# A change to a kernel

A Trainium2 kernel in Tile for eight cores. Each change is traced through the code before it is run; then its result is given, and at the end why.

## The inputs

From the reference program:

~~~python
kernel_name = 'mk_seq_postln_d1_jaxref_r4_3b8f8a'
~~~

The reference program's inputs, by name, type and shape, before any split over the cores:

~~~text
L0_attn_hidden_states: bfloat16 [8, 512, 512]
L0_attn_in_proj_w: bfloat16 [2048, 512]
L0_attn_conv_w: bfloat16 [1024, 4]
L0_attn_conv_b: bfloat16 [1024]
L0_attn_x_proj_w: bfloat16 [64, 1024]
L0_attn_dt_proj_w: bfloat16 [1024, 32]
L0_attn_dt_proj_b: bfloat16 [1024]
L0_attn_A_log: bfloat16 [1024, 16]
L0_attn_D: bfloat16 [1024]
L0_attn_out_proj_w: bfloat16 [512, 1024]
L0_ffn_gate_w: bfloat16 [8, 512]
L0_ffn_expert_w: bfloat16 [8, 512, 512]
L0_ffn_expert_b: bfloat16 [8, 512]
~~~

## The kernel

This version passes the check below.

~~~python
from concourse import mybir
import concourse.bass as bass
F32 = mybir.dt.float32
BF = mybir.dt.bfloat16
FH = mybir.dt.float16
AF = mybir.ActivationFunctionType
ALU = mybir.AluOpType
AX = ("core_a", "core_b", "hbm")
T = 128
NCH = 4
M = 8
NS = 16
NG = NCH * M * 4
def input_shard_spec():
    return {
        "L0_attn_hidden_states": (AX, None, None),
        "L0_ffn_expert_w": (AX, None, None),
        "L0_attn_out_proj_w": (None, AX),
    }
def kernel(tc, ins, outs):
    nc = tc.nc
    PS = bass.MemoryType.PSUM
    g = {k.split("_", 2)[2] if k.startswith("L0_attn") or k.startswith("L0_ffn") else k: v for k, v in ins.items()}
    hid, w_in, conv_w, conv_b = g["hidden_states"], g["in_proj_w"], g["conv_w"], g["conv_b"]
    w_x, w_dt, b_dt, A_log, D_, w_o = g["x_proj_w"], g["dt_proj_w"], g["dt_proj_b"], g["A_log"], g["D"], g["out_proj_w"]
    gate_w, ew, eb = g["gate_w"], g["expert_w"], g["expert_b"]
    out = outs[0]
    groups = [list(range(8))]
    from contextlib import ExitStack
    with ExitStack() as st:
        pool = lambda name, bufs, **k: st.enter_context(tc.tile_pool(name=name, bufs=bufs, **k))
        cst = pool("cst", 1)
        stg = pool("stg", 2)
        wk = pool("wk", 2)
        wk1 = pool("wk1", 1)
        wk3 = pool("wk3", 3)
        dr = pool("dr", 2, space=bass.MemoryType.DRAM)
        pA = pool("pA", 2, space=PS)
        pB = pool("pB", 2, space=PS)
        pY = pool("pY", 1, space=PS)
        pM = pool("pM", 3, space=PS)
        st.enter_context(tc.manual_schedule(engines=None))
        x_sb = cst.tile([128, NCH, 512], BF, name="x_sb")
        ident = cst.tile([128, 128], BF, name="ident")
        identh = cst.tile([128, 128], FH, name="identh")
        ones = cst.tile([128, T], BF, name="ones")
        cw16 = cst.tile([128, M, 5], BF, name="cw16")
        cw = cst.tile([128, M, 5], F32, name="cw")
        smallw = wk3.tile([128, 2048], BF, name="h")
        xpn = smallw[:, 0:1024]
        dtn = smallw[:, 1024:2048].rearrange("p (m k) -> p m k", m=M)
        al = cst.tile([128, M, NS], BF, name="al")
        A32 = cst.tile([128, M, NS], F32, name="A32")
        D16 = cst.tile([128, M], BF, name="D16")
        gwn = wk.tile([128, 512], BF, name="te")
        ebp = cst.tile([128, 512], BF, name="ebp")
        bias1 = cst.tile([128, 1], F32, name="bias1")
        g16 = cst.tile([128, 128], BF, name="g16")
        wT = cst.tile([128, 4, 2048], BF, name="wT")
        wall = cst.tile([128, 8, 5, 512], BF, name="wall")
        Dw = cst.tile([128, M, 5, 128], BF, name="Dw")
        DA = cst.tile([128, M, NS, 128], BF, name="DA")
        DD = cst.tile([128, M, 128], BF, name="DD")
        xpT = cst.tile([128, M, 128], BF, name="xpT")
        dtT = cst.tile([128, 1024], BF, name="dtT")
        gwT = cst.tile([128, 4, 128], BF, name="gwT")
        hl = cst.tile([128, M, NS], BF, name="hl")
        NDA = 4
        dAb = [cst.tile([128, 4, T], F32, name=f"dA{i}") for i in range(NDA)]
        py4 = pY.tile([128, 4, T], F32, name="py4")
        wxs = stg.tile([128, 8, 512], BF, name="stg")
        wzs = stg.tile([128, 8, 512], BF, name="stg")
        nc.sync.dma_start(out=x_sb[:, 0, :], in_=hid[0, 0:128, :])
        for i in range(2):
            nc.sync.dma_start(out=wxs[:, 4 * i:4 * i + 4, :], in_=w_in[512 * i:512 * i + 512, :].rearrange("(m p) k -> p m k", p=128))
        nc.scalar.dma_start(out=cw16[:, :, 0:4], in_=conv_w[:, :].rearrange("(m p) k -> p m k", p=128))
        nc.scalar.dma_start(out=cw16[:, :, 4:5], in_=conv_b[:].rearrange("(m p o) -> p m o", p=128, o=1))
        nc.scalar.dma_start(out=al[:], in_=A_log[:, :].rearrange("(m p) n -> p m n", p=128))
        nc.gpsimd.memset(ident[:], 1.0)
        nc.gpsimd.affine_select(out=ident[:], in_=ident[:], pattern=[[-1, 128]], compare_op=ALU.is_equal, fill=0.0, base=0, channel_multiplier=1)
        nc.gpsimd.memset(smallw[:], 0.0)
        nc.gpsimd.memset(bias1[:], 1.0)
        nc.gpsimd.affine_select(out=bias1[:], in_=bias1[:], pattern=[[0, 1]], compare_op=ALU.is_equal, fill=0.0, base=-32, channel_multiplier=1)
        nc.gpsimd.memset(gwn[:], 0.0)
        nc.gpsimd.memset(ones[:], 1.0)
        nc.gpsimd.tensor_copy(identh[:], ident[:])
        for i in range(NDA):
            nc.gpsimd.memset(dAb[i][:, :, 0:1], 0.0)
        nc.scalar.dma_start(out=xpn[0:32, :], in_=w_x[0:32, :])
        nc.scalar.dma_start(out=xpn[64:80, :], in_=w_x[48:64, :])
        nc.scalar.dma_start(out=xpn[96:112, :], in_=w_x[32:48, :])
        nc.scalar.dma_start(out=dtn[:, :, 0:32], in_=w_dt[:, :].rearrange("(m p) k -> p m k", p=128))
        nc.scalar.dma_start(out=dtn[:, :, 32:33], in_=b_dt[:].rearrange("(m p o) -> p m o", p=128, o=1))
        nc.sync.dma_start(out=D16[:], in_=D_[:].rearrange("(m p) -> p m", p=128))
        for i in range(2):
            nc.sync.dma_start(out=wzs[:, 4 * i:4 * i + 4, :], in_=w_in[1024 + 512 * i:1536 + 512 * i, :].rearrange("(m p) k -> p m k", p=128))
        nc.sync.dma_start(out=x_sb[:, 1:4, :], in_=hid[0, 128:512, :].rearrange("(c p) k -> p c k", p=128))
        nc.sync.dma_start(out=gwn[0:8, :], in_=gate_w[:, :])
        alt = [0]
        def pmt(dt=F32, shape=(4, 128)):
            if wide[0]:
                alt[0] = (alt[0] + 1) % 7
                p, nm = [(pM, "pm"), (pA, "pa"), (pM, "pm"), (pB, "pb"), (pM, "pm"), (pA, "pa"), (pB, "pb")][alt[0]]
                return p.tile([128, *shape], dt, name=nm)
            return pM.tile([128, *shape], dt, name="pm")
        wide = [True]
        def acopy(d, s):
            nc.scalar.copy(d, s)
        def vcopy(d, s):
            nc.vector.tensor_copy(d, s)
        def transpose4(dst, srcs, ev, dt=BF):
            p = pmt(dt)
            for j, s in enumerate(srcs):
                nc.tensor.transpose(p[:, j, :], s, (ident if dt == BF else identh)[:])
            ev(dst, p[:])
        def load_exp_ln():
            nc.scalar.add_instruction(mybir.InstLoadActFuncSet(name=nc.get_next_instruction_name(), act_func_set_id=6, engine=mybir.EngineType.Activation))
        def prep_w(half, m, ev):
            src = wzs if half else wxs
            mm = half * 8 + m
            transpose4(wT[:, :, mm * 128:(mm + 1) * 128], [src[:, m, kt * 128:(kt + 1) * 128] for kt in range(4)], ev)
        def prep_Dw(hf):
            for m in range(hf * 4, hf * 4 + 4):
                for k in range(5):
                    nc.vector.tensor_scalar(out=Dw[:, m, k, :], in0=ident[:], scalar1=cw[:, m, k:k + 1], scalar2=None, op0=ALU.mult)
        def prep_xpT(hf, ev):
            transpose4(xpT[:, hf * 4:hf * 4 + 4, :], [xpn[:, (hf * 4 + j) * 128:(hf * 4 + j + 1) * 128] for j in range(4)], ev)
        def prep_dtT(hf, ev):
            transpose4(dtT[:, hf * 512:(hf + 1) * 512].rearrange("p (j d) -> p j d", j=4), [dtn[:, hf * 4 + j, :] for j in range(4)], ev)
        def prep_DA_v(m):
            for n in range(NS):
                nc.vector.tensor_scalar(out=DA[:, m, n, :], in0=ident[:], scalar1=A32[:, m, n:n + 1], scalar2=None, op0=ALU.mult)
        def prep_DA_p(m):
            nc.gpsimd.tensor_tensor(out=DA[:, m], in0=ident[:].unsqueeze(1).to_broadcast([128, NS, 128]),
                                    in1=A32[:, m].unsqueeze(2).to_broadcast([128, NS, 128]), op=ALU.mult)
        def prep_DD():
            nc.gpsimd.tensor_tensor(out=DD[:], in0=ident[:].unsqueeze(1).to_broadcast([128, M, 128]),
                                    in1=D16[:].unsqueeze(2).to_broadcast([128, M, 128]), op=ALU.mult)
        own = {}
        def own_load():
            own["n"] = stg.tile([128, 8, 512], BF, name="stg")
            nc.sync.dma_start(out=own["n"][:, 0:4, :], in_=ew[0].rearrange("(a p) k -> p a k", p=128))
            nc.sync.dma_start(out=own["n"][:, 4, :].rearrange("p (a k) -> p a k", a=4), in_=w_o[:, :].rearrange("(a p) k -> p a k", p=128))
            nc.sync.dma_start(out=ebp[0:8, :], in_=eb[:, :])
            own["t"] = stg.tile([128, 8, 512], BF, name="stg")
        def own_T(i):
            n, t = own["n"], own["t"]
            if i < 4:
                srcs = [n[:, a, i * 128:(i + 1) * 128] for a in range(4)]
            else:
                srcs = [n[:, 4, a * 128:(a + 1) * 128] for a in range(4)]
            transpose4(t[:, i, :].rearrange("p (a o) -> p a o", a=4), srcs, acopy)
        def own_send():
            with tc.collective(replica_groups=groups, shared_outs=[wall[:]], sems=1) as cc:
                (recv,) = cc.sems
                inc = cc.remote_dma_broadcast_einops(wall[:], own["t"][:, 0:5, :], remote_sem=recv, repeat="R p a f -> S p R a f")
                cc.wait_inc(recv, inc, acquire=[wall[:]])
        def prep_gate():
            transpose4(gwT[:], [gwn[:, kt * 128:(kt + 1) * 128] for kt in range(4)], acopy)
        S = [dict() for _ in range(NCH)]
        def pro_xT(c):
            s = S[c]
            s["xT"] = wk1.tile([128, 4, T], BF, name="xT")
            transpose4(s["xT"][:], [x_sb[:, c, kt * 128:(kt + 1) * 128] for kt in range(4)], acopy)
            s["xin"] = wk.tile([128, M, 3 + T], FH, name="xin")
            if c == 0:
                nc.gpsimd.memset(s["xin"][:, :, 0:3], 0.0)
            else:
                nc.gpsimd.tensor_copy(s["xin"][:, :, 0:3], S[c - 1]["xin"][:, :, T:T + 3])
        def mm_w(c, p, j, m):
            for kt in range(4):
                nc.tensor.matmul(p[:, j, :], wT[:, kt, m * 128:(m + 1) * 128], S[c]["xT"][:, kt, :], start=(kt == 0), stop=(kt == 3))
        def pro_in(c, i, ev=acopy):
            s = S[c]
            if i % 2 == 0:
                s["pin"] = pmt()
            p = s["pin"]
            for j in (2 * (i % 2), 2 * (i % 2) + 1):
                mm_w(c, p, j, (i // 2) * 4 + j)
            if i % 2:
                hf = i // 2
                ev(s["xin"][:, hf * 4:hf * 4 + 4, 3:3 + T], p[:])
        def pro_conv(c, i):
            s = S[c]
            if i % 2 == 0:
                s["pc", i // 2] = pmt()
            p = s["pc", i // 2]
            for j in (2 * (i % 2), 2 * (i % 2) + 1):
                m = (i // 2) * 4 + j
                for k in range(4):
                    nc.tensor.matmul(p[:, j, :], Dw[:, m, k, :], s["xin"][:, m, k:k + T], start=(k == 0), stop=False)
                nc.tensor.matmul(p[:, j, :], Dw[:, m, 4, :], ones[:], start=False, stop=True)
        def pro_z(c, i):
            s = S[c]
            if i % 2 == 0:
                s["pz", i // 2] = pmt()
            for j in (2 * (i % 2), 2 * (i % 2) + 1):
                mm_w(c, s["pz", i // 2], j, 8 + (i // 2) * 4 + j)
        def silu_x(c, hf):
            s = S[c]
            if hf == 0:
                s["xc"] = wk.tile([128, M, T], FH, name="xc")
            nc.scalar.activation(s["xc"][:, hf * 4:hf * 4 + 4, :], s["pc", hf][:], AF.Silu)
        def silu_z(c, hf):
            s = S[c]
            if hf == 0:
                s["sz"] = wk.tile([128, M, T], FH, name="sz")
            nc.scalar.activation(s["sz"][:, hf * 4:hf * 4 + 4, :], s["pz", hf][:], AF.Silu)
        def pro_silu(c):
            silu_x(c, 0)
            silu_x(c, 1)
            pro_z(c, 2)
            pro_z(c, 3)
            silu_z(c, 0)
            silu_z(c, 1)
            load_exp_ln()
        def pro_xp(c):
            s = S[c]
            xc = s["xc"]
            p = pmt(F32, (512,))
            for m in range(M):
                nc.tensor.matmul(p[:, 0:T], xpT[:, m, :], xc[:, m, :], start=(m == 0), stop=(m == M - 1))
            for m in range(M):
                nc.tensor.matmul(p[:, T:T + NS], xc[:, m, :], xpT[:, m, 96:112], start=(m == 0), stop=(m == M - 1))
            s["dtC"] = wk.tile([128, T], BF, name="dtC")
            nc.scalar.activation(s["dtC"][:], p[:, 0:T], AF.Identity, bias=bias1[:])
            s["BT"] = wk.tile([128, NS], F32, name="BT")
            nc.scalar.copy(s["BT"][:], p[:, T:T + NS])
            cd = dr.tile([NS, T], BF, name="cd")
            nc.sync.dma_start(out=cd[:], in_=s["dtC"][64:80, :])
            s["Cb"] = wk.tile([128, NS, T], BF, name="Cb")
            nc.sync.dma_start(out=s["Cb"][:], in_=cd[:].partition_broadcast(128))
        def pro_Bd(c, q):
            s = S[c]
            if q == 0:
                s["Bd"] = wk.tile([128, NS, T], BF, name="Bd")
            if c == 0:
                for n in range(4 * q, 4 * q + 4):
                    nc.vector.tensor_scalar(out=s["Bd"][:, n, :], in0=ident[:], scalar1=s["BT"][:, n:n + 1], scalar2=None, op0=ALU.mult)
            else:
                nc.gpsimd.tensor_tensor(out=s["Bd"][:, 4 * q:4 * q + 4, :], in0=ident[:].unsqueeze(1).to_broadcast([128, 4, 128]),
                                        in1=s["BT"][:, 4 * q:4 * q + 4].unsqueeze(2).to_broadcast([128, 4, 128]), op=ALU.mult)
        def pro_dt(c, hf):
            s = S[c]
            if hf == 0:
                s["dl"] = wk.tile([128, M, T], BF, name="dl")
            p = pmt()
            for j in range(4):
                m = hf * 4 + j
                nc.tensor.matmul(p[:, j, :], dtT[:, m * 128:(m + 1) * 128], s["dtC"][:], start=True, stop=True)
            a = wk.tile([128, 4, T], F32, name="spa")
            nc.scalar.activation(a[:], p[:], AF.Abs)
            nc.scalar.activation(a[:], a[:], AF.Exp, scale=-1.0)
            nc.scalar.activation(a[:], a[:], AF.Ln, bias=1.0)
            s["spp", hf] = (p, a)
        def pro_sp(c, hf):
            s = S[c]
            p, a = s["spp", hf]
            sl = slice(hf * 4, hf * 4 + 4)
            nc.vector.scalar_tensor_tensor(out=s["dl"][:, sl, :], in0=p[:], scalar=0.0, in1=a[:], op0=ALU.max, op1=ALU.add)
            u = wk.tile([128, 4, T], BF, name="u")
            nc.vector.tensor_tensor(out=u[:], in0=s["dl"][:, sl, :], in1=s["xc"][:, sl, :], op=ALU.mult)
            s["u", hf] = u
        def pro_u(c, hf):
            s = S[c]
            if hf == 0:
                s["uT"] = wk.tile([128, 1024], BF, name="uT")
            transpose4(s["uT"][:, hf * 512:(hf + 1) * 512].rearrange("p (j d) -> p j d", j=4), [s["u", hf][:, j, :] for j in range(4)], acopy)
        def pro_da0(c):
            s = S[c]
            e = wk1.tile([128, M, NS], F32, name="e0")
            nc.gpsimd.tensor_tensor(out=e[:], in0=A32[:], in1=s["dl"][:, :, 0:1].to_broadcast([128, M, NS]), op=ALU.mult)
            s["da0"] = wk1.tile([128, M, NS], F32, name="da0")
            nc.scalar.activation(s["da0"][:], e[:], AF.Exp)
        gt = {}
        def g_pa(G):
            c, m, q = G // 32, (G // 4) % 8, G % 4
            s = S[c]
            pa = pA.tile([128, 4, T], F32, name="pa")
            for j in range(4):
                nc.tensor.matmul(pa[:, j, :], DA[:, m, 4 * q + j, :], s["dl"][:, m, :], start=True, stop=True)
            s["pa", m, q] = pa
        def g_exp(G):
            c, m, q = G // 32, (G // 4) % 8, G % 4
            dA = dAb[G % NDA]
            nc.scalar.activation(dA[:, :, 1:], S[c]["pa", m, q][:, :, 1:], AF.Exp)
        def g_pb(G):
            c, m, q = G // 32, (G // 4) % 8, G % 4
            s = S[c]
            pb = pB.tile([128, 4, T], F32, name="pb")
            nc.tensor.matmul(pb[:].rearrange("p a t -> p (a t)"), s["uT"][:, m * 128:(m + 1) * 128],
                             s["Bd"][:, 4 * q:4 * q + 4, :].rearrange("p a t -> p (a t)"), start=True, stop=(c == 0))
            if c > 0:
                nc.tensor.matmul(pb[:, :, 0], ident[:], gt[c, m][:, 4 * q:4 * q + 4], start=False, stop=True)
            s["pb", m, q] = pb
        def g_gt(c, m):
            if 0 < c < NCH:
                gt[c, m] = wk.tile([128, NS], BF, name="gt")
                nc.gpsimd.tensor_tensor(out=gt[c, m][:], in0=S[c]["da0"][:, m, :], in1=hl[:, m, :], op=ALU.mult)
        def g_scan(G):
            c, m, q = G // 32, (G // 4) % 8, G % 4
            s = S[c]
            if q == 0:
                s["h", m] = wk3.tile([128, NS, T], BF, name="h")
            nc.vector.tensor_tensor_scan(s["h", m][:, 4 * q:4 * q + 4, :].rearrange("p a t -> p (a t)"),
                                         dAb[G % NDA][:].rearrange("p a t -> p (a t)"), s["pb", m, q][:].rearrange("p a t -> p (a t)"),
                                         0.0, ALU.mult, ALU.add)
        def g_prod(G):
            c, m, q = G // 32, (G // 4) % 8, G % 4
            s = S[c]
            h = s["h", m]
            pr = wk3.tile([128, 8, T], BF, name="pr")
            k = 4 * (q - 1)
            nc.gpsimd.tensor_tensor(out=pr[:], in0=h[:, k:k + 8, :], in1=s["Cb"][:, k:k + 8, :], op=ALU.mult)
            s["pr", m, q] = pr
            if q == 3 and c + 1 < NCH:
                nc.gpsimd.tensor_copy(hl[:, m, :], h[:, :, T - 1])
        def g_py(G, half):
            c, m, q = G // 32, (G // 4) % 8, G % 4
            s = S[c]
            py = py4[:, m % 4, :]
            if q == 1 and half == 0:
                nc.tensor.matmul(py, DD[:, m, :], s["xc"][:, m, :], start=True, stop=False)
            for j in range(4 * half, 4 * half + 4):
                nc.tensor.matmul(py, ident[:], s["pr", m, q][:, j, :], start=False, stop=(q == 3 and j == 7))
        def g_gate(c, m):
            s = S[c]
            if m == 0:
                s["yg"] = wk1.tile([128, M, T], BF, name="yg")
            nc.vector.tensor_tensor(out=s["yg"][:, m, :], in0=py4[:, m % 4, :], in1=s["sz"][:, m, :], op=ALU.mult)
        def ln_stats(src, eps=1e-5):
            st6 = wk.tile([128, 6], F32, name="st6")
            mv = wk.tile([128, 2], F32, name="mv")
            rs = wk.tile([128, 2], F32, name="rs")
            ve = wk.tile([128, 2], F32, name="ve")
            nc.vector.bn_stats(st6[:], src)
            nc.vector.bn_aggr(mv[:], st6[:])
            nc.vector.tensor_scalar(out=ve[:, 0:1], in0=mv[:, 1:2], scalar1=eps, scalar2=None, op0=ALU.add)
            nc.vector.tensor_scalar(out=ve[:, 1:2], in0=mv[:, 0:1], scalar1=-1.0, scalar2=None, op0=ALU.mult)
            nc.scalar.activation(rs[:, 0:1], ve[:, 0:1], AF.Ln)
            nc.scalar.activation(rs[:, 0:1], rs[:, 0:1], AF.Exp, scale=-0.5)
            nc.scalar.activation(rs[:, 1:2], ve[:, 1:2], AF.Copy, scale=rs[:, 0:1])
            return rs
        def ln_apply(dst, src, rs):
            nc.scalar.activation(dst, src, AF.Identity, bias=rs[:, 1:2], scale=rs[:, 0:1])
        def epi_out(c, i):
            s = S[c]
            if i == 0:
                s["po"] = pmt(F32, (512,))
                nc.tensor.matmul(s["po"][:], ident[:], x_sb[:, c, :], start=True, stop=False)
            for m in ((0, 1), (2, 3, 4), (5, 6, 7))[i]:
                nc.tensor.matmul(s["po"][:], s["yg"][:, m, :], wall[:, m, 4, :], start=False, stop=(m == M - 1))
        def epi_ln1(c):
            s = S[c]
            s["rs1"] = ln_stats(s["po"][:])
            s["x1"] = wk1.tile([128, 512], FH, name="x1")
            ln_apply(s["x1"][:], s["po"][:], s["rs1"])
        def epi_x1T(c):
            s = S[c]
            s["x1T"] = wk1.tile([128, 4, T], FH, name="x1T")
            transpose4(s["x1T"][:], [s["x1"][:, kt * 128:(kt + 1) * 128] for kt in range(4)], acopy, FH)
        def epi_gate1(c):
            s = S[c]
            p = pmt(F32, (512,))
            for kt in range(4):
                nc.tensor.matmul(p[:, 0:8], s["x1T"][:, kt, :], gwT[:, kt, 0:8], start=(kt == 0), stop=(kt == 3))
            lg = wk1.tile([128, 8], F32, name="lg")
            nc.vector.tensor_copy(lg[:], p[:, 0:8])
            t8 = wk1.tile([128, 8], F32, name="t8")
            nc.vector.max(t8[:], lg[:])
            nm = wk1.tile([128, 1], F32, name="nm")
            nc.vector.tensor_scalar(out=nm[:], in0=t8[:, 0:1], scalar1=-1.0, scalar2=None, op0=ALU.mult)
            e8 = wk1.tile([128, 8], F32, name="e8")
            nc.scalar.activation(e8[:], lg[:], AF.Exp, bias=nm[:])
            s["gate"] = (lg, t8, e8)
        def epi_gate2(c):
            s = S[c]
            lg, t8, e8 = s["gate"]
            ge = wk.tile([128, 8], F32, name="ge")
            sm = wk.tile([128, 1], F32, name="sm")
            nc.vector.scalar_tensor_tensor(out=ge[:], in0=lg[:], scalar=t8[:, 1:2], in1=e8[:], op0=ALU.is_ge, op1=ALU.mult, accum_out=sm[:])
            nc.vector.reciprocal(sm[:], sm[:])
            nc.vector.tensor_scalar(out=ge[:], in0=ge[:], scalar1=sm[:], scalar2=None, op0=ALU.mult)
            s["ge"] = ge
            nc.vector.tensor_copy(g16[:, 0:8], ge[:])
        def epi_gate3(c):
            s = S[c]
            pt = pmt(BF)
            nc.tensor.transpose(pt[:, 0, :], g16[:], ident[:])
            s["gT"] = wk1.tile([128, 128], BF, name="gT")
            nc.scalar.copy(s["gT"][:], pt[:, 0, :])
        def epi_moe_mm(c, e):
            s = S[c]
            p = pmt(F32, (512,))
            for kt in range(4):
                nc.tensor.matmul(p[:], s["x1T"][:, kt, :], wall[:, e, kt, :], start=(kt == 0), stop=(kt == 3))
            s["pe", e] = p
        def epi_moe_ev(c, e):
            s = S[c]
            te = wk.tile([128, 512], BF, name="te")
            nc.scalar.activation(te[:], s["pe", e][:], AF.Copy, scale=s["ge"][:, e:e + 1])
            s["te", e] = te
        def epi_moe_pf(c):
            s = S[c]
            s["pf"] = pmt(F32, (512,))
            nc.tensor.matmul(s["pf"][:], identh[:], s["x1"][:], start=True, stop=False)
            nc.tensor.matmul(s["pf"][:], s["gT"][:], ebp[:], start=False, stop=False)
        def epi_moe_acc(c, e):
            s = S[c]
            nc.tensor.matmul(s["pf"][:], ident[:], s["te", e][:], start=False, stop=(e == 7))
        def epi_fin(c):
            s = S[c]
            rs = ln_stats(s["pf"][:])
            s["res"] = wk1.tile([128, 512], BF, name="res")
            ln_apply(s["res"][:], s["pf"][:], rs)
        def epi_send(c):
            s = S[c]
            ev = stg.tile([128, 8, 512], BF, name="stg")
            with tc.collective(replica_groups=groups, shared_outs=[ev[:]], sems=1) as cc:
                (recv,) = cc.sems
                inc = cc.remote_dma_broadcast_einops(ev[:], s["res"][:], remote_sem=recv, repeat="R p f -> S p R f")
                cc.wait_inc(recv, inc, acquire=[ev[:]])
            s["ev"] = ev
        def epi_store(c):
            nc.sync.dma_start(out=out[:, c * 128:(c + 1) * 128, :].rearrange("r p f -> p r f"), in_=S[c]["ev"][:])
        def U(cost, gap, f, *a):
            return (cost, gap, lambda: f(*a))
        def pro_phase1(c):
            L = [U(264, 0, pro_xT, c)]
            L += [U(528, 1 if i == 0 else 0, pro_in, c, i) for i in range(4)]
            L += [U(660, 1 if i == 0 else 0, pro_conv, c, i) for i in range(4)]
            L += [U(528, 0, pro_z, c, i) for i in range(2)]
            return L
        def pro_phase2(c):
            A = [U(1100, 1, pro_xp, c), U(264, 1, pro_dt, c, 0), U(0, 1, pro_sp, c, 0), U(264, 0, pro_dt, c, 1), U(0, 1, pro_sp, c, 1)]
            B = [U(0, 0, pro_Bd, c, 0), U(264, 1, pro_u, c, 0), U(0, 0, pro_Bd, c, 1), U(264, 0, pro_u, c, 1), U(0, 0, pro_Bd, c, 2), U(0, 0, pro_Bd, c, 3), U(0, 0, pro_da0, c)]
            return A, B
        def weave(A, B):
            out_ = []
            na, nb = len(A), len(B)
            ib = 0
            for ia, a in enumerate(A):
                out_.append(a)
                while ib * na < (ia + 1) * nb and ib < nb:
                    out_.append(B[ib])
                    ib += 1
            return out_ + B[ib:]
        def moe_units(c):
            L = []
            for e in range(8):
                L.append(U(1060, 0, epi_moe_mm, c, e))
                L.append(U(0, 0, epi_moe_ev, c, e))
                if e == 0:
                    L.append(U(530, 0, epi_moe_pf, c))
                else:
                    L.append(U(264, 0, epi_moe_acc, c, e - 1))
            L.append(U(264, 1, epi_moe_acc, c, 7))
            L.append(U(0, 0, epi_fin, c))
            return L
        def bg_list(c):
            if c == 0:
                L = []
                for m in range(8):
                    L.append(U(264, 0, prep_w, 1, m, acopy))
                L += [U(528, 1 if i == 0 else 0, pro_z, 0, i) for i in range(4)]
                L.append(U(0, 0, lambda: [silu_z(0, 0), silu_z(0, 1), load_exp_ln()]))
                L.append(U(0, 0, own_load))
                L += pro_phase1(1)
                L.append(U(1056, 1, pro_silu, 1))
                L.append(U(264, 0, prep_gate))
                L += [U(264, 0, own_T, i) for i in range(5)]
                A, B = pro_phase2(1)
                L += A + B
                L.append(U(0, 0, own_send))
                return L
            e = c - 1
            E1 = [U(800, 0, epi_out, e, 0), U(800, 0, epi_out, e, 1), U(800, 0, epi_out, e, 2), U(0, 1, epi_ln1, e)]
            E2 = [U(264, 2, epi_x1T, e), U(100, 1, epi_gate1, e), U(0, 2, epi_gate2, e), U(60, 1, epi_gate3, e)]
            if c + 1 < NCH:
                P1 = pro_phase1(c + 1)
                L = P1[0:5] + [U(0, "s6", lambda: None)] + E1[0:3] + P1[5:7] + E1[3:] + P1[7:9] + E2[0:1] + P1[9:]
                A, B = pro_phase2(c + 1)
                L += [U(1056, 0, pro_silu, c + 1)] + weave(A, E2[1:])
                L += weave(moe_units(e), B)
            else:
                L = [U(0, "s6", lambda: None)] + E1 + E2 + moe_units(e)
            L += [U(0, 2, epi_send, e), U(0, 5, epi_store, e)]
            return L
        nc.vector.tensor_copy(cw[:], cw16[:])
        prep_Dw(0)
        pro_xT(0)
        load_exp_ln()
        nc.scalar.activation(A32[:], al[:], AF.Exp)
        nc.gpsimd.tensor_scalar(out=A32[:], in0=A32[:], scalar1=-1.0, scalar2=None, op0=ALU.mult)
        for m in range(3, 6):
            prep_DA_p(m)
        prep_DD()
        for m in range(8):
            prep_w(0, m, acopy if m % 2 else vcopy)
            if m in (3, 5):
                pro_in(0, (m - 3) // 2, acopy)
            if m == 7:
                pro_in(0, 2, acopy)
                pro_in(0, 3, acopy)
        prep_Dw(1)
        prep_xpT(0, vcopy)
        prep_xpT(1, vcopy)
        for i in range(4):
            pro_conv(0, i)
        silu_x(0, 0)
        silu_x(0, 1)
        load_exp_ln()
        prep_dtT(0, vcopy)
        prep_dtT(1, vcopy)
        prep_DA_v(0)
        pro_xp(0)
        pro_dt(0, 0)
        pro_dt(0, 1)
        for q in range(4):
            pro_Bd(0, q)
        pro_sp(0, 0)
        pro_sp(0, 1)
        pro_u(0, 0)
        pro_u(0, 1)
        prep_DA_v(1)
        prep_DA_v(2)
        nc.gpsimd.memset(g16[:], 0.0)
        nc.gpsimd.memset(ebp[:], 0.0)
        for m in range(6, 8):
            prep_DA_p(m)
        wide[0] = False
        g_pa(0)
        g_pa(1)
        g_exp(0)
        g_exp(1)
        g_pa(2)
        g_pb(0)
        bg = []
        PYL = 4
        end = NG + PYL + 2
        for G in range(end):
            k = G % 32
            if k == 0 and G < NG:
                assert not bg, len(bg)
                bg = bg_list(G // 32)
                total = sum(u[0] for u in bg)
                nun = len(bg)
                spent, since, done = 0.0, 9, 0
            if G + 3 < NG:
                g_pa(G + 3)
            if G + 2 < NG:
                g_exp(G + 2)
            if G + 1 < NG:
                if (G + 1) % 4 == 0 and (G + 1) // 32 > 0:
                    pass
                g_pb(G + 1)
            if G < NG:
                g_scan(G)
                if G % 2 == 1:
                    g_prod(G)
                if G % 4 == 1 and G + 4 < NG:
                    g_gt((G + 4) // 32, ((G + 4) // 4) % 8)
            for half in range(2):
                P = G - PYL - half
                if P >= 0 and P % 2 == 1 and P < NG:
                    g_py(P, half)
                    if P % 4 == 3 and half == 1:
                        g_gate(P // 32, (P // 4) % 8)
            since += 1
            last = (k == 31 or G >= NG - 1)
            while bg:
                cost, gap, f = bg[0]
                if gap == "s6":
                    if k < 6:
                        break
                elif since < gap and not last:
                    break
                if not last and spent + cost / 2 > total * (k + 1) / 29.0 and done * 29.0 > nun * (k + 1):
                    break
                bg.pop(0)
                f()
                spent += cost
                done += 1
                since = 0
        wide[0] = True
        c = NCH - 1
        for i in range(3):
            epi_out(c, i)
        epi_ln1(c)
        epi_x1T(c)
        epi_gate1(c)
        epi_gate2(c)
        for e in range(8):
            epi_moe_mm(c, e)
            if e == 1:
                epi_gate3(c)
                epi_moe_pf(c)
            epi_moe_ev(c, e)
            if e > 1:
                epi_moe_acc(c, e - 1)
            elif e == 1:
                epi_moe_acc(c, 0)
        epi_moe_acc(c, 7)
        epi_fin(c)
        epi_send(c)
        epi_store(c)
~~~

## The check

Each version is built for the chip and then run in the instruction-level simulator with its race detector on. The run must end, and the outputs must be finite and agree with the reference within bounds. A version can fail by a data race, a semaphore race, a deadlock, NaN or inf, wrong values, a read of memory that it has not written, or a refusal by the build. The simulator fills memory that was never written with NaN and refuses most reads of bytes that still belong to an earlier tile. Tile gives a tile its slot at its first write; tiles of one tag take their slots in the order in which the code first writes them, while other ready work may be reordered; a deadlock over slots is found when the kernel is built. The race detector takes semaphore waits and drains, with what follows from them, as order. Queue order serves between TensorE's matmuls and transposes, except in the row-tile case below; on another engine it does not order a compute instruction's write after an earlier compute instruction's read, whatever the distance. It also counts as data races, when nothing orders them, two engines on one PSUM bank and 32-partition quadrant, reads included; two matmuls from different row tiles of one tiling mode into one bank and quadrant; and two Pool instructions in which different Q7 cores both read or both write the same 16 partitions, the cores being counted from each operand's start partition. A wait on an engine's compute instruction covers its earlier compute instructions. Most reads of SBUF or PSUM bytes last written under another tensor's name are refused, padding included.

## Change 1, to the kernel above

~~~diff
--- before.py
+++ after.py
@@ -46,7 +46,7 @@
         ones = cst.tile([128, T], BF, name="ones")
         cw16 = cst.tile([128, M, 5], BF, name="cw16")
         cw = cst.tile([128, M, 5], F32, name="cw")
-        smallw = wk3.tile([128, 2048], BF, name="h")
+        smallw = wk.tile([128, 2048], BF, name="h")
         xpn = smallw[:, 0:1024]
         dtn = smallw[:, 1024:2048].rearrange("p (m k) -> p m k", m=M)
         al = cst.tile([128, M, NS], BF, name="al")
@@ -65,7 +65,7 @@
         dtT = cst.tile([128, 1024], BF, name="dtT")
         gwT = cst.tile([128, 4, 128], BF, name="gwT")
         hl = cst.tile([128, M, NS], BF, name="hl")
-        NDA = 4
+        NDA = 6
         dAb = [cst.tile([128, 4, T], F32, name=f"dA{i}") for i in range(NDA)]
         py4 = pY.tile([128, 4, T], F32, name="py4")
         wxs = stg.tile([128, 8, 512], BF, name="stg")
@@ -196,23 +196,23 @@
                 s["pz", i // 2] = pmt()
             for j in (2 * (i % 2), 2 * (i % 2) + 1):
                 mm_w(c, s["pz", i // 2], j, 8 + (i // 2) * 4 + j)
+            if i == 0:
+                s["sz"] = wk.tile([128, M, T], FH, name="sz")
+            if i % 2:
+                hf = i // 2
+                acopy(s["sz"][:, hf * 4:hf * 4 + 4, :], s["pz", hf][:])
         def silu_x(c, hf):
             s = S[c]
             if hf == 0:
                 s["xc"] = wk.tile([128, M, T], FH, name="xc")
             nc.scalar.activation(s["xc"][:, hf * 4:hf * 4 + 4, :], s["pc", hf][:], AF.Silu)
-        def silu_z(c, hf):
-            s = S[c]
-            if hf == 0:
-                s["sz"] = wk.tile([128, M, T], FH, name="sz")
-            nc.scalar.activation(s["sz"][:, hf * 4:hf * 4 + 4, :], s["pz", hf][:], AF.Silu)
+        def silu_z(c):
+            sz = S[c]["sz"]
+            nc.scalar.activation(sz[:], sz[:], AF.Silu)
         def pro_silu(c):
             silu_x(c, 0)
             silu_x(c, 1)
-            pro_z(c, 2)
-            pro_z(c, 3)
-            silu_z(c, 0)
-            silu_z(c, 1)
+            silu_z(c)
             load_exp_ln()
         def pro_xp(c):
             s = S[c]
@@ -301,7 +301,7 @@
             c, m, q = G // 32, (G // 4) % 8, G % 4
             s = S[c]
             if q == 0:
-                s["h", m] = wk3.tile([128, NS, T], BF, name="h")
+                s["h", m] = wk.tile([128, NS, T], BF, name="h")
             nc.vector.tensor_tensor_scan(s["h", m][:, 4 * q:4 * q + 4, :].rearrange("p a t -> p (a t)"),
                                          dAb[G % NDA][:].rearrange("p a t -> p (a t)"), s["pb", m, q][:].rearrange("p a t -> p (a t)"),
                                          0.0, ALU.mult, ALU.add)
@@ -428,8 +428,8 @@
         def pro_phase1(c):
             L = [U(264, 0, pro_xT, c)]
             L += [U(528, 1 if i == 0 else 0, pro_in, c, i) for i in range(4)]
-            L += [U(660, 1 if i == 0 else 0, pro_conv, c, i) for i in range(4)]
-            L += [U(528, 0, pro_z, c, i) for i in range(2)]
+            L += [U(528, 0, pro_z, c, i) for i in range(4)]
+            L += [U(660, 0, pro_conv, c, i) for i in range(4)]
             return L
         def pro_phase2(c):
             A = [U(1100, 1, pro_xp, c), U(264, 1, pro_dt, c, 0), U(0, 1, pro_sp, c, 0), U(264, 0, pro_dt, c, 1), U(0, 1, pro_sp, c, 1)]
@@ -463,10 +463,10 @@
                 for m in range(8):
                     L.append(U(264, 0, prep_w, 1, m, acopy))
                 L += [U(528, 1 if i == 0 else 0, pro_z, 0, i) for i in range(4)]
-                L.append(U(0, 0, lambda: [silu_z(0, 0), silu_z(0, 1), load_exp_ln()]))
+                L.append(U(0, "hole3", lambda: [silu_z(0), load_exp_ln()]))
                 L.append(U(0, 0, own_load))
                 L += pro_phase1(1)
-                L.append(U(1056, 1, pro_silu, 1))
+                L.append(U(0, "hole4", pro_silu, 1))
                 L.append(U(264, 0, prep_gate))
                 L += [U(264, 0, own_T, i) for i in range(5)]
                 A, B = pro_phase2(1)
@@ -478,12 +478,12 @@
             E2 = [U(264, 2, epi_x1T, e), U(100, 1, epi_gate1, e), U(0, 2, epi_gate2, e), U(60, 1, epi_gate3, e)]
             if c + 1 < NCH:
                 P1 = pro_phase1(c + 1)
-                L = P1[0:5] + [U(0, "s6", lambda: None)] + E1[0:3] + P1[5:7] + E1[3:] + P1[7:9] + E2[0:1] + P1[9:]
+                L = P1[0:7] + [U(0, "s8", lambda: None)] + E1[0:3] + P1[7:9] + E1[3:] + P1[9:11] + E2[0:1] + P1[11:]
                 A, B = pro_phase2(c + 1)
-                L += [U(1056, 0, pro_silu, c + 1)] + weave(A, E2[1:])
+                L += [U(0, "hole4", pro_silu, c + 1)] + weave(A, E2[1:])
                 L += weave(moe_units(e), B)
             else:
-                L = [U(0, "s6", lambda: None)] + E1 + E2 + moe_units(e)
+                L = [U(0, "s8", lambda: None)] + E1 + E2 + moe_units(e)
             L += [U(0, 2, epi_send, e), U(0, 5, epi_store, e)]
             return L
         nc.vector.tensor_copy(cw[:], cw16[:])
@@ -529,16 +529,20 @@
         for m in range(6, 8):
             prep_DA_p(m)
         wide[0] = False
-        g_pa(0)
-        g_pa(1)
-        g_exp(0)
-        g_exp(1)
-        g_pa(2)
+        LE = NDA - 2
+        npa = 0
+        exp_done = {-1: 0.0, -2: 0.0}
+        act_free = 0.0
+        for n in range(2):
+            g_pa(n)
+            g_exp(n)
+            exp_done[n] = 0.0
+            npa += 1
         g_pb(0)
         bg = []
         PYL = 4
-        end = NG + PYL + 2
-        for G in range(end):
+        GTL = 3
+        for G in range(NG + PYL + GTL + 1):
             k = G % 32
             if k == 0 and G < NG:
                 assert not bg, len(bg)
@@ -546,14 +550,16 @@
                 total = sum(u[0] for u in bg)
                 nun = len(bg)
                 spent, since, done = 0.0, 9, 0
-            if G + 3 < NG:
-                g_pa(G + 3)
-            if G + 2 < NG:
-                g_exp(G + 2)
             if G + 1 < NG:
-                if (G + 1) % 4 == 0 and (G + 1) // 32 > 0:
-                    pass
                 g_pb(G + 1)
+            emitted = 0
+            while npa < NG and npa <= G + LE and emitted < 2 and (exp_done[npa - 2] <= G + 0.5 or npa <= G + 1):
+                g_pa(npa)
+                g_exp(npa)
+                act_free = max(act_free, G) + 0.45
+                exp_done[npa] = act_free
+                npa += 1
+                emitted += 1
             if G < NG:
                 g_scan(G)
                 if G % 2 == 1:
@@ -564,21 +570,26 @@
                 P = G - PYL - half
                 if P >= 0 and P % 2 == 1 and P < NG:
                     g_py(P, half)
-                    if P % 4 == 3 and half == 1:
-                        g_gate(P // 32, (P // 4) % 8)
+            P = G - PYL - GTL
+            if P >= 0 and P % 4 == 0:
+                g_gate((P - 1) // 32, ((P - 1) // 4) % 8) if P > 0 else None
             since += 1
             last = (k == 31 or G >= NG - 1)
             while bg:
                 cost, gap, f = bg[0]
-                if gap == "s6":
-                    if k < 6:
+                hole = 0
+                if gap == "s8":
+                    if k < 8:
                         break
+                elif isinstance(gap, str):
+                    hole = int(gap[4:])
                 elif since < gap and not last:
                     break
                 if not last and spent + cost / 2 > total * (k + 1) / 29.0 and done * 29.0 > nun * (k + 1):
                     break
                 bg.pop(0)
                 f()
+                act_free = max(act_free, G) + hole
                 spent += cost
                 done += 1
                 since = 0
~~~

### Trace

**Step 1. The diff, hunk by hunk.**
- `smallw` and `s["h", m]` move from `wk3` (3 slots) to `wk` (2 slots), tag "h", 4096 bytes per partition per slot.
- `NDA` goes from 4 to 6, so two more `dA{i}` tiles of 4*128*4 = 2048 bytes.
- `pro_z` now makes `s["sz"]` at i = 0. At odd i it evacuates `s["pz", hf]` into it with `acopy` (ScalarE).
- `silu_z(c)` becomes one in-place Silu over the whole of `sz`; `pro_silu` no longer calls `pro_z`.
- `pro_phase1` holds 4 in, 4 z and 4 conv units (13 with `pro_xT`), z before conv.
- In `bg_list`, "s6" becomes "s8", `P1[0:7]` precedes it, and "hole" strings replace some gaps.
- The main loop emits `g_pb` first and paces `g_pa`/`g_exp` with `npa`. `g_gate` moves 3 trips later (`GTL = 3`), and the loop ends at NG+PYL+GTL+1.

**Step 2. Space.** Tag "h" falls from 3*4096 to 2*4096 bytes and `dA` grows by 2*2048. The net change is 0 bytes, so this closes.

**Step 3. Tag "h" with two slots.** The order is `smallw`, h(0,0), h(0,1), and so on. h(0,1) takes the slot of `smallw`, whose last readers (`prep_xpT`, `prep_dtT`) come before the main loop. The scan at G = 4(m+2) needs the products of h(m), emitted at 4m+1 and 4m+3, and the `hl` copy, also at 4m+3. All are earlier in the code, so this closes.

**Step 4. `dAb` with six buffers.** The memset of column 0 runs over `range(NDA)`, so the two new buffers get their zero column. `g_exp(npa)` with npa <= G+4 overwrites the buffer of scan npa-6 <= G-2, emitted earlier. Does every scan have its exp? npa starts at 2, and the `or npa <= G + 1` arm forces emission, so npa >= G+2 before `g_scan(G)`. `pA` has 2 slots, and pa(n) needs only exp(n-2), emitted earlier. This closes.

**Step 5. Is `dl` of the next chunk emitted before `g_pa` looks ahead 4?** pa(32) can come at G = 28. In period 0 the list has 47 units and cost 15092, with 34 units before `pro_xp`. The pacing breaks only when both cost and count are ahead, so `pro_xp` comes near k = 21 to 24 and `pro_sp(1,1)` a few trips later, before k = 28. No lookup failure is seen.

**Step 6. The gate moved later.** With P = G-7 and P = 4m+4, `g_gate` of m falls at G = 4m+11, where it was 4m+8.
- The `py4` column m%4 is started again at 4(m+4)+5 = 4m+21, after the gate.
- The next group's `start=True` at 4m+9 clears only bits of the bank. The Trainium skill's PSUM page says data outside the output stays readable.
- The last trip is G = 135, P = 128, which gives gate (3,7), so none is lost.

**Step 7. Does `yg` (one slot) close a cycle with `epi_out`?** The first gate of the next chunk falls at k = 11, so `epi_out` of the old chunk must be emitted in k = 8 to 10. For period 1:
- The total cost is 7128+2400+424+1628+528+11122 = 23230, about 801 per trip.
- The units number 13+1+4+4+1+5+7+26+2 = 63, about 2.17 per trip.
- k = 0 pops `pro_xT` only, because `pro_in` 0 has gap 1 and `since` is 0.
- k = 1 pops in0 to in3, giving spent 2376 and done 5. For z0, 2640 > 1602 and 145 > 126, so the loop breaks.
- k = 2: for z0, 2640 > 2403 but 145 > 189 is false, so it pops. For z1, 3168 > 2403 but 174 > 189 is false, so it pops. Spent is 3432, done 7, and "s8" holds.
- k = 8 has limit 7209: "s8" and the three `epi_out` units pop at 4232, 5032 and 5832.

gate(0,7) is at G = 39, k = 7, before the `epi_out` units, and gate(1,0) is at k = 11, after them. This closes.

**Step 8. `sz`, two slots in `wk`, now written early.** Step 7 shows z1 of chunk 2 popped at k = 2 of period 1, G = 34. Its line `acopy(s["sz"][:, hf * 4:hf * 4 + 4, :], s["pz", hf][:])` is the first write of sz(2). sz(0) and sz(1) hold the two slots, since sz(1) was first written in period 0, so sz(2) needs the slot of sz(0).

Who still reads sz(0)? `g_gate` has `in1=s["sz"][:, m, :]`. gate(0,6) is at G = 35 and gate(0,7) at G = 39. Both come after G = 34 in emission, so the ScalarE copy must wait for a VectorE instruction emitted five trips later.

Can VectorE reach gate(0,7) without ScalarE passing that copy?
- At G = 39, `g_scan(39)` precedes gate(0,7) on VectorE.
- It reads `dAb[39 % 6]`, which `g_exp(39)` writes on ScalarE.
- At G = 34 the bound `npa <= G + LE` allows exps up to 38 at most, so `g_exp(39)` is emitted at G >= 35, behind the copy.

The PSUM page states that ScalarE and VectorE queues are strict FIFO. The cycle is: copy(sz2) waits for gate(0,7), which sits behind scan(39), which waits for exp(39), which sits behind copy(sz2).

**Step 9. Could pacing or reordering dissolve it?** Were z1 held at k = 2, the cost test at k = 3 (3168 against 3204) would release it. "s8" stands after it in `P1[0:7]`, so nothing holds it to k = 7. The kernel enters `tc.manual_schedule(engines=None)`. What `None` selects is not printed, but the hand-interleaved emission indicates that the code order is kept. A scheduler free to move `g_exp(39)` ahead of the copy would break the cycle; this is the one remaining doubt.

**Step 10. Was the old code different?** There `sz` was first written in `silu_z`, inside `pro_silu`, after the "s6" marker and `epi_out`. gate(0,7) was at G = 36, k = 4. The read therefore preceded the write, and the count agrees with the passing code.

**Step 11. Remaining places.** In period 0 sz(0) and sz(1) find free slots. Among the `pM` tiles of period 1 from the first pin to pc1 (pin, pin, pz0, po, pz1, pc0, x1T, pc1), the tile three earlier is released by code emitted before each one's first write. In-place Silu reads and writes the same fp16 elements of SBUF, which is ordinary for ScalarE. Period 2 repeats the cycle of step 8 with sz(3) and gate(1,7).

**Step 12. Weighing.** No race, unwritten read or space excess was found. The one fault is the slot cycle on `sz` at G = 34, which follows from the emission order and would be met when the kernel is built. The forecast is a deadlock over slots.

Verdict before the run: it deadlocks (chance of passing: 8 in 100).

### Result

The version deadlocked.

~~~text
concourse.bass_interp.DeadlockException: Deadlock detected!
Tile sz_1453 (needed by I-1462, InstTensorCopy from kernel.py::108) is waiting for a slot of tag 'sz' (without tag= or offset=, a tile's tag is its name) of pool 'wk' (bufs=2); all of that tag's slots are held by sz_665, sz_860.
Tile pa_1499 (needed by I-1500, InstMatmult from kernel.py::281) is waiting for a slot of tag 'pa' (without tag= or offset=, a tile's tag is its name) of pool 'pA' (bufs=2); all of that tag's slots are held by pa_1466, pa_1484.
If the tiles on a line above must be live at the same time, raise bufs= for their tag or give some of them another tag.
Core 0, ins I-1471, InstActivation from kernel.py::286 deadlocked waiting for instruction I-1462, InstTensorCopy from kernel.py::108 to start in instruction I-1471
Core 0, ins I-1489, InstActivation from kernel.py::286 deadlocked waiting for instruction I-1471, InstActivation from kernel.py::286 to start in instruction I-1489
Core 0, ins I-1501, InstMatmult from kernel.py::281 deadlocked waiting for instruction I-1500, InstMatmult from kernel.py::281 to start in instruction I-1501
Core 0, ins I-1502, InstMatmult from kernel.py::281 deadlocked waiting for instruction I-1500, InstMatmult from kernel.py::281 to start in instruction I-1502
Core 0, ins I-1504, InstActivation from kernel.py::286 deadlocked waiting for instruction I-1502, InstMatmult from kernel.py::281 to complete in instruction I-1504
Core 0, ins I-1504, InstActivation from kernel.py::286 deadlocked waiting for instruction I-1503, InstMatmult 
~~~

## Trying a fix

Step 8 found this fault. The message's sz_1453, needed by copy I-1462, waits on sz_665 and sz_860; activations I-1471 and I-1489 queue behind it. The repair must put the z units after `gate(e,7)`, hence behind "s8"; `P1[0:7]` is shared by periods 1 and 2.

~~~diff
--- before.py
+++ after.py
@@ -479,5 +479,5 @@
             if c + 1 < NCH:
                 P1 = pro_phase1(c + 1)
-                L = P1[0:7] + [U(0, "s8", lambda: None)] + E1[0:3] + P1[7:9] + E1[3:] + P1[9:11] + E2[0:1] + P1[11:]
+                L = P1[0:5] + [U(0, "s8", lambda: None)] + E1[0:3] + P1[5:9] + E1[3:] + P1[9:11] + E2[0:1] + P1[11:]
                 A, B = pro_phase2(c + 1)
                 L += [U(0, "hole4", pro_silu, c + 1)] + weave(A, E2[1:])
~~~

The first write of `sz` now comes at k = 8 or later, after gate(e,7) at k = 7. All three `epi_out` units and four z units fit the cost limit 7209 at k = 8, before the next `yg` at k = 11. Space, unit count and total stay the same; `po`, `pz0`, `pz1` fit three `pM` slots. `pro_da0` stays at k = 26, after its last `g_gt` at k = 25. Reading `py4` during another column's open group remains a small risk. Chance of passing: 86 in 100.

The patched version passed the check.

The run confirms that the slot cycle is gone and that no fault showed behind it; the patched version was not run on a chip. The patch cures the fault and gives up only the early emission of z0 and z1 before "s8". "The repair must put the z units after `gate(e,7)`" is too strong: z0 writes only PSUM, so of the z units only z1's copy into `sz` stood in the cycle. The same line serves periods 1 and 2, so no other place is left.

## Why change 1 failed

The rule is the check's own: a tile takes its slot at its first write, in code order. With both slots of `wk`'s tag "sz" held, a first write emitted ahead of the last read of the oldest tile is fatal once that read depends on work queued behind the write.

The original kernel first wrote the `sz` of chunks 2 and 3 in `silu_z`, called from `pro_silu` after "s6" and `epi_out`, with gate(0,7) at k = 4. That order protected these lines.

On a chip. The build stops while the instructions are being ordered, so no program exists and nothing reaches a chip.

The trace in hindsight. The forecast of a deadlock was right, and step 8 decided it. The recount agrees with step 7: 23230 cost, 63 units, z1 popped at k = 2 with spent 3432 and done 7.

Step 9's open doubt about `manual_schedule(engines=None)` is settled for these instructions: the exp activations were not moved ahead of the copy. The message names the tag and both holders but not the gate; gate(0,7) as the last reader follows from the code.

The repeat with sz(3) in step 11 was not reached in the failing run. The patched version passed with z0 and z1 behind "s8" in both periods, which fits that reading but does not test the repeat alone.

To carry over. When a tile's first write moves earlier in a hand-interleaved emission, or its last reader moves later, count the trip of each. If the write comes first with all slots of its tag held, look for instructions queued behind it that the last reader needs.
